# A change to a kernel

A Trainium2 kernel in raw Bass. Each change is traced through the code before it is run; then its result is given, and at the end why.

## The inputs

From the reference program:

~~~python
kernel_name = 'mk_prb_d1_jaxref_r4_fb2474'
_drawn_inputs = setup_inputs
def setup_inputs(seed: int=0):
    np.random.seed(seed)
    _w = jnp.asarray
    def _L0_attn_setup():
        import jax, jax.numpy as jnp
        import numpy as np
        B, S, E = (2, 512, 256)
        H, D = (16, 64)
        def _attention(q, k, v):
            dtype = q.dtype
            logits = jnp.einsum('bqhd,bkhd->bhqk', q.astype(jnp.float32), k.astype(jnp.float32))
            logits = logits / jnp.sqrt(jnp.float32(q.shape[-1]))
            mask = jnp.tril(jnp.ones((q.shape[1], q.shape[1]), dtype=jnp.bool_))
            neg = jnp.asarray(-0.7 * jnp.finfo(logits.dtype).max, dtype=logits.dtype)
            logits = jnp.where(mask, logits, neg)
            probs = jax.nn.softmax(logits, axis=-1).astype(dtype)
            return jnp.einsum('bhqk,bkhd->bqhd', probs, v)
        key = jax.random.key(seed)
        k1, k2, k3 = jax.random.split(key, 3)
        x = jax.random.normal(k1, (B, S, E), dtype=jnp.float32)
        w_qkv = jax.random.normal(k2, (E, H, 3 * D), dtype=jnp.float32) * 0.01
        w_out = jax.random.normal(k3, (H, D, E), dtype=jnp.float32) * 0.01
        return {'x': x, 'w_qkv': w_qkv, 'w_out': w_out}
    _L0_attn_in = _L0_attn_setup()
    def _L0_ffn_setup():
        import jax, jax.numpy as jnp
        import numpy as np
        E = 8
        K = 2
        CAP_FACTOR = 1.0
        key = jax.random.key(seed)
        k0, k1, k2, k3 = jax.random.split(key, 4)
        B, S, M, H = (4, 512, 256, 1024)
        x = jax.random.normal(k0, (B, S, M), jnp.float32)
        wg = jax.random.normal(k1, (M, E), jnp.float32) * 0.02
        w1 = jax.random.normal(k2, (E, M, H), jnp.float32) * 0.02
        b1 = jnp.zeros((E, H), jnp.float32)
        w2 = jax.random.normal(k3, (E, H, M), jnp.float32) * 0.02
        b2 = jnp.zeros((E, M), jnp.float32)
        return {'x': x, 'wg': wg, 'w1': w1, 'b1': b1, 'w2': w2, 'b2': b2}
    _L0_ffn_in = _L0_ffn_setup()
    _d = {'L0_attn_x': _L0_attn_in['x'], 'L0_attn_w_qkv': _L0_attn_in['w_qkv'], 'L0_attn_w_out': _L0_attn_in['w_out'], 'L0_ffn_wg': _L0_ffn_in['wg'], 'L0_ffn_w1': _L0_ffn_in['w1'], 'L0_ffn_b1': _L0_ffn_in['b1'], 'L0_ffn_w2': _L0_ffn_in['w2'], 'L0_ffn_b2': _L0_ffn_in['b2']}
    _x0 = _d['L0_attn_x']
    _d['L0_attn_x'] = jax.random.normal(jax.random.fold_in(jax.random.key(seed), 1), (8, 1024, 256), dtype=_x0.dtype)
    del _x0
    return _d
def setup_inputs(seed=0):
    import zlib
    import numpy as np
    out = dict(_drawn_inputs(seed))
    spreads = {'L0_ffn_b1': (0.0, 0.308), 'L0_ffn_b2': (0.0, 0.1)}
    factors = {'L0_attn_w_qkv': 8.0, 'L0_attn_w_out': 8.0}
    for name, (base, spread) in spreads.items():
        noise = np.random.default_rng([zlib.crc32(name.encode()), seed]).standard_normal(out[name].shape)
        drawn = base * np.exp(spread * noise) if base else spread * noise
        out[name] = jnp.asarray(drawn.astype(out[name].dtype))
    for name, factor in factors.items():
        out[name] = (out[name] * factor).astype(out[name].dtype)
    return out
~~~

## The kernel

This version passes the check below. Parts that the changes do not touch are left out, as marked.

~~~python
from contextlib import ExitStack
import numpy as np
import concourse.bass as bass
from concourse import mybir
F32, F32R, BF16 = mybir.dt.float32, mybir.dt.float32r, mybir.dt.bfloat16
U32 = mybir.dt.uint32
ALU, ACT, AX = mybir.AluOpType, mybir.ActivationFunctionType, mybir.AxisListType
P = 128
BATCH, SEQ, MODEL = 8, 1024, 256
TOKENS = BATCH * SEQ
TILES = TOKENS // P
MC = MODEL // P
HEADS, HDIM = 16, 64
PAIRS = HEADS // 2
QT = SEQ // P
EXPERTS, TOPK, HIDDEN = 8, 2, 1024
CAP = TOPK * TOKENS // EXPERTS
SLOTS = EXPERTS * CAP
HC = HIDDEN // P
# ... lines 20 to 22 left out
class Count:
    def __init__(self, sem, per, start=0):
        self.sem, self.per, self.start = sem, per, start
    def at(self, n, k):
        return n * self.per + (self.start + k)
def apart(eng, sem):
    eng.sem_inc(sem, 1)
def constants(nc, ctx):
# ... lines 31 to 33 left out
    with ExitStack() as tmp:
        s_set, s_done = (tmp.enter_context(nc.semaphore(n)) for n in ("s_const_set", "s_const"))
# ... lines 36 to 47 left out
def layernorm_and_router(nc, k, x, wg, xn_dram, logits):
    UT, RING = 4, 4
# ... lines 50 to 56 left out
    with ExitStack() as c:
        sb = lambda n, s, d=F32: c.enter_context(nc.sbuf_tensor(n, s, d))
        ps = lambda n, s: c.enter_context(nc.psum_tensor(n, s, F32))
        sem = lambda n: c.enter_context(nc.semaphore(n))
        two = lambda f: [f(i) for i in range(2)]
        x4 = [sb(f"x4_{i}", [P, UT, MODEL]) for i in range(RING)]
        xn4 = [sb(f"xn4_{i}", [P, UT, MODEL]) for i in range(RING)]
        xT = two(lambda i: sb(f"xT_{i}", [P, UT * MC, P]))
# ... lines 65 to 75 left out
        s_wg, s_wz, s_eps, s_apart = sem("s_wg"), sem("s_wz"), sem("s_eps"), sem("s_apart_ln")
# ... lines 77 to 105 left out
        def _(e):
# ... lines 107 to 110 left out
            e.dma_start(wg_sb[:, :, 0:EXPERTS], wg.rearrange("(c p) n -> p c n", p=P)).then_inc(s_wg, 16)
# ... lines 112 to 127 left out
        def _(e):
# ... lines 129 to 138 left out
            def invert(n, h):
# ... lines 140 to 146 left out
                step(e.scalar_tensor_tensor(sq[:], mv[h][:, :, 1], EPS, sq[:], ALU.add, ALU.mult), 3)
                step(e.tensor_scalar(sq[:], sq[:], -0.5, 1.5, ALU.mult, ALU.add), 4)
                step(e.tensor_tensor(rstd[h][:], guess[:], sq[:], ALU.mult), 5)
# ... lines 150 to 158 left out
            def body(i, first, last):
# ... lines 160 to 174 left out
        def _(e):
            def body(i, first, last):
                for q in range(RING):
                    u = i * RING + q
                    e.wait_ge(refine.sem, refine.at(2 * i + q // CU, 5))
                    apart(e, s_apart)
                    if not first:
                        e.wait_ge(out_[q].sem, out_[q].at(i - 1, 16))
                        apart(e, s_apart)
                        e.wait_ge(tr.sem, tr.at(u - RING, 1))
                        apart(e, s_apart)
# ... lines 186 to 188 left out
        def _(e):
            e.wait_ge(s_eps, 1)
            def sqrt(n, h):
                e.wait_ge(aggr.sem, aggr.at(n, 1))
                e.activation(root[h][:], mv[h][:, :, 1], ACT.Sqrt, bias=eps[:, 0:1]).then_inc(rooted.sem, 1)
            def take(u, b):
                e.wait_ge(lg.sem, lg.at(u, 1))
                e.activation(lT[b][:], pL[b][:], ACT.Copy).then_inc(lgc.sem, 1)
            def keep(u, b):
                e.wait_ge(gt.sem, gt.at(u, 1))
                apart(e, s_apart)
                e.activation(logits[:, bass.ds(u * UT, UT), :], pG[b][:, :, 0:EXPERTS], ACT.Copy).then_inc(gtc.sem, 1)
            def body(i, first, last):
                for q in range(RING):
                    u, b = i * RING + q, q % 2
                    if q % CU == 0 and not (last and q >= CU):
# ... lines 205 to 208 left out
                    for h in range(2):
                        ins = e.activation(xT[b][:, 4 * h:4 * h + 4, :].rearrange("p a b -> p (a b)"), pT[b][:, h, :], ACT.Copy)
# ... lines 211 to 218 left out
        def _(e):
# ... lines 220 to 232 left out
            def product(u, b, first):
# ... lines 234 to 236 left out
                for m in range(MC):
                    for t in range(UT):
                        ins = e.matmul(pL[b][t * COLS:(t + 1) * COLS, :], wg_sb[:, m, :], xT[b][:, t * MC + m, :],
# ... lines 240 to 246 left out
            def body(i, first, last):
                for q in range(RING):
                    u = i * RING + q
                    if not (first and q == 0):
                        product(u - 1, (q + 1) % 2, first and q < 3)
                    transposes(u, q, first and q < 2)
                    if not (first and q == 0):
                        turn(u - 1, (q + 1) % 2, first and q < 3)
# ... lines 255 to 261 stand in the diff
        sb = lambda n, s, d=F32: c.enter_context(nc.sbuf_tensor(n, s, d))
        sem = lambda n: c.enter_context(nc.semaphore(n))
        two = lambda f: [f(i) for i in range(2)]
        shape = [P, TILES, E]
        choices = [P, TOPK, TILES]
# ... lines 267 to 273 left out
        part = two(lambda i: sb(f"part{i}", choices, U32))
        token = sb("token", [P, TILES])
        GT = 2
        GROUPS, MARKS, RING = TILES // GT, GT * TOPK, 4
# ... lines 278 to 283 left out
        pD, pN = (c.enter_context(nc.psum_tensor(n, [P, TOPK, E, TILES], F32)) for n in ("pD", "pN"))
        pS = c.enter_context(nc.psum_tensor("pS", [P, SLOT_TILES], F32))
        s_iota, s_chain, s_exp, s_hot, s_cnt, s_max = (
            sem(n) for n in ("s_iota", "s_chain", "s_exp", "s_hot", "s_cnt", "s_max"))
        s_apart = two(lambda i: sem(f"s_apart_route{i}"))
# ... lines 289 to 292 left out
        block = c.enter_context(nc.Block())
        wide = lambda t: t.rearrange("p (t o) -> p t o", o=1).to_broadcast(shape)
        @block.sync
        def _(e):
            prefetch(e)
        @block.gpsimd
        def _(e):
# ... lines 300 to 303 left out
            biases(e)
        @block.vector
        def _(e):
# ... lines 307 to 312 left out
            chain(e.tensor_reduce(mx[:], logits[:], AX.X, ALU.max))
            e.tensor_tensor(w[:], logits[:], wide(mx[:]), ALU.subtract).then_inc(s_max, 1)
# ... lines 315 to 317 left out
            chain(e.tensor_tensor(score[:], ex[:], wide(mx[:]), ALU.mult))
            e.wait_ge(s_iota, 1)
            for j in range(TOPK):
                chain(e.tensor_reduce(top[:, j, :], score[:], AX.X, ALU.max))
                chain(e.tensor_tensor(w[:], score[:], wide(top[:, j, :]), ALU.is_equal))
                chain(e.tensor_tensor(w[:], w[:], ramp[:], ALU.mult))
                chain(e.tensor_reduce(down[:, j, :], w[:], AX.X, ALU.max))
                e.tensor_tensor(hot[:, j], w[:], wide(down[:, j, :]), ALU.is_equal).then_inc(s_hot, 1)
                if j == 0:
                    e.wait_ge(s_hot, 1)
                    chain(e.scalar_tensor_tensor(score[:], hot[:, j], -4.0, score[:], ALU.mult, ALU.add))
            chain(e.tensor_tensor(tot[:], top[:, 0, :], top[:, 1, :], ALU.add))
            chain(e.reciprocal(mx[:], tot[:]))
            for j in range(TOPK):
                e.tensor_tensor(top[:, j, :], top[:, j, :], mx[:], ALU.mult)
# ... lines 333 to 339 left out
            for j in range(TOPK):
                ins = e.tensor_tensor(rank[:, j], rank[:, j], hot[:, j].rearrange("p t e -> p e t"), ALU.mult)
# ... lines 342 to 344 left out
            chain(e.tensor_tensor(pos[:], pos[:], val[:], ALU.mult))
            chain(e.scalar_tensor_tensor(col[:], down[:], -float(CAP), pos[:], ALU.mult, ALU.add))
            row = pick[:, :, 0:TOPK].rearrange("p t j -> p j t")
            chain(e.tensor_scalar(row, col[:], float(E * CAP), None, ALU.add))
            e.tensor_tensor(pick[:, :, TOPK:].bitcast(F32).rearrange("p t j -> p j t"), top[:], val[:], ALU.mult)
            e.tensor_scalar(part[0][:], row, P - 1, None, ALU.bitwise_and)
            chain(e.tensor_scalar(part[1][:], row, P.bit_length() - 1, None, ALU.logical_shift_right))
            e.tensor_copy(slot_low[:].rearrange("p t j -> p j t"), part[0][:])
            chain(e.tensor_copy(high[:], part[1][:]))
            chain(e.scalar_tensor_tensor(high[:], high[:], 1.0, val[:], ALU.add, ALU.mult))
            chain(e.tensor_scalar(slot_high[:].rearrange("p t j -> p j t"), high[:], 1.0, None, ALU.subtract))
            def marks(i, first):
                for b in range(RING):
                    g = RING * i + b
                    if not first:
                        e.wait_ge(added.sem, added.at(g - RING, 1))
                        apart(e, s_apart[0])
                    for slot, at, done_ in ((slot_high, at_high, high_), (slot_low, at_low, low_)):
                        e.tensor_tensor(at[b][:], column[:], slot[:, bass.ds(g * GT, GT), :].rearrange("p t (j o) -> p (t j) o", o=1).to_broadcast([P, MARKS, P]),
# ... lines 364 to 366 left out
            with e.Fori(1, GROUPS // RING) as i:
                marks(i, False)
            e.wait_ge(added.sem, added.at(GROUPS - 1, 1))
            e.tensor_copy(slot_token[:], pS[:])
        @block.scalar
# ... lines 372 to 378 stand in the diff
                    g = RING * i + b
                    if not first:
                        e.wait_ge(added.sem, added.at(g - RING, 1))
                        apart(e, s_apart[1])
                    e.wait_ge(high_.sem, high_.at(g, 1))
                    apart(e, s_apart[1])
                    for t in range(GT):
                        ms = slice(t * TOPK, (t + 1) * TOPK)
                        ins = e.activation(put[b][:, ms, :], at_high[b][:, ms, :], ACT.Copy,
                                           scale=token[:, bass.ds(g * GT + t, 1)])
# ... lines 389 to 393 left out
        def _(e):
            for j in range(TOPK):
                e.wait_ge(s_hot, j + 1)
                flat = lambda t: t[:, j].rearrange("p e t -> p (e t)")
                by_expert = hot[:, j].rearrange("p t e -> p e t")
                e.matmul(flat(pD), k["below"][:], by_expert, start=True, stop=True)
                ins = e.matmul(flat(pN), k["ones"][:], by_expert, start=True, stop=True)
            ins.then_inc(s_cnt, 1)
            def add(i, first, last):
                for b in range(RING):
# ... lines 404 to 406 left out
                    for m in range(MARKS):
                        ins = e.matmul(pS[:], at_low[b][:, m, :], put[b][:, m, :], start=(first and b == 0 and m == 0),
                                       stop=(last and b == RING - 1 and m == MARKS - 1))
                    ins.then_inc(added.sem, 1)
            add(0, True, False)
            with e.Fori(1, GROUPS // RING - 1) as i:
                add(i, False, False)
# ... lines 414 to 437 stand in the diff
        sb = lambda n, s, d=F32: ctx.enter_context(nc.sbuf_tensor(n, s, d))
        sem = lambda n: ctx.enter_context(nc.semaphore(n))
        self.wr = sb("wr", [P, MC * 2, 2 * HDIM])
        self.wh, self.wl = (sb(f"w{n}", [P, MC * 2, 2 * HDIM], F32R) for n in "hl")
        self.wvr = sb("wvr", [P, MC, 4, HDIM])
        self.wvh, self.wvl = (sb(f"wv{n}", [P, MC, 4 * HDIM], F32R) for n in "hl")
        self.late = sb("late", [P, SEQ], BF16)
        self.per = SEQ // MODEL
# ... lines 446 to 448 left out
        self.xnv = xn_dram.rearrange("(t p) m -> t p m", p=P)
        self.raw_q = self.wr[:, :, 0:HDIM]
        self.wr_ = [self.wr[:, 2 * m:2 * m + 2].rearrange("p h (k d) -> p k h d", k=2) for m in range(MC)]
        self.wh_, self.wl_ = ([w[:, 2 * m:2 * m + 2].rearrange("p k (h d) -> p k h d", h=2) for m in range(MC)]
                              for w in (self.wh, self.wl))
        self.s_w, self.s_whi, self.s_wlo, self.s_late = (sem(f"s_start_{n}") for n in ("w", "whi", "wlo", "late"))
        self.s_xn = [sem(f"s_start_xn{i}") for i in range(len(self.pr))]
        self.s_yst = [sem(f"s_yst{i}") for i in range(4)]
    def load(self, e):
        for m in range(MC):
            e.dma_start(self.wr[:, 2 * m:2 * m + 2], self.wv[0][:, m, :, 0:2 * HDIM]).then_inc(self.s_w, 16)
            e.dma_start(self.wvr[:, m], self.wvv[0][:, m, :, 2 * HDIM:]).then_inc(self.s_w, 16)
        for i, room in enumerate(self.pr):
            n = min(self.per, self.TILES - self.per * i)
            e.dma_start(room[:, 0:n * MODEL].rearrange("p (t m) -> p t m", m=MODEL),
                        self.xnv[self.per * i:self.per * i + n].rearrange("t p m -> p t m")).then_inc(self.s_xn[i], 16)
    def split(self, e):
        flat = lambda w: w.rearrange("p a b -> p (a b)")
        e.memset(self.late[:], 0.0).then_inc(self.s_late, 1)
        e.wait_ge(self.s_late, 1)
        e.affine_select(self.late[:, SEQ - P:], self.late[:, SEQ - P:], [[-1, P]], ALU.is_ge, -MASKED, base=0,
                        channel_multiplier=1).then_inc(self.s_late, 1)
        e.wait_ge(self.s_w, 64)
        e.tensor_scalar(self.raw_q, self.raw_q, -QSCALE, 1.0, ALU.mult, ALU.mult).then_inc(self.s_whi, 1)
        for m in range(MC):
            e.tensor_scalar(self.wvh[:, m], flat(self.wvr[:, m]), 1.0, 1.0, ALU.mult, ALU.mult).then_inc(self.s_whi, 1)
        e.wait_ge(self.s_whi, 1 + MC)
        for m in range(MC):
            e.tensor_scalar(self.wh_[m], self.wr_[m], 1.0, 1.0, ALU.mult, ALU.mult).then_inc(self.s_whi, 1)
        e.wait_ge(self.s_whi, 1 + 2 * MC)
        for m in range(MC):
# ... lines 480 to 486 stand in the diff
    GT = GS // P
    with ExitStack() as c:
        sb = lambda n, s, d=F32: c.enter_context(nc.sbuf_tensor(n, s, d))
        ps = lambda n, s: c.enter_context(nc.psum_tensor(n, s, F32))
        sem = lambda n: c.enter_context(nc.semaphore(n))
# ... lines 492 to 508 stand in the diff
        pY = two(lambda i: ps(f"pY{i}", [P, MODEL]))
# ... lines 510 to 526 stand in the diff
        block = c.enter_context(nc.Block())
        NE = EXPERTS // 2
        row = lambda v, e: v[bass.ds(e, 1)]
        def loop(eng, body):
            body(0, True, False)
# ... lines 532 to 545 stand in the diff
                for par in range(2):
# ... lines 547 to 565 stand in the diff
                            if first and par == 0 and g == 0:
                                continue
# ... lines 568 to 573 stand in the diff
                e.dma_start(yv_d[(GROUPS - 1) * GT + t], yb[t][:]).then_inc(yst[t].sem, 16)
        @block.gpsimd
        def _(e):
            def gather(sg, half, q, first=False):
                if not first:
                    e.wait_ge(gat[q].sem, gat[q].at(half - 1, 16 * GT))
                    apart(e, s_apart[0])
                    e.wait_ge(tX.sem, tX.at(sg - 2, 1))
                    apart(e, s_apart[0])
                e.tensor_copy(idx[q][:], slot_token[:, bass.ds(sg * GT, GT)]).then_inc(staged.sem, 1)
                e.wait_ge(staged.sem, staged.at(sg, 1))
                apart(e, s_apart[0])
# ... lines 586 to 597 stand in the diff
                for par in range(2):
                    x = 2 * i + par
                    for g in range(PER):
# ... lines 601 to 609 stand in the diff
        def _(e):
# ... lines 611 to 646 stand in the diff
            rows(0, 0, 0, True)
            e.wait_ge(s_b1c0, 1)
            def body(i, first, last):
                for par in range(2):
                    x = 2 * i + par
                    for g in range(PER):
                        sg = PER * x + g
# ... lines 654 to 665 stand in the diff
            loop(e, body)
            for t in range(GT):
# ... lines 668 to 683 stand in the diff
                    e.wait_ge(s_b1c0, 1)
                    e.activation(b1c[par][:], b1T[:, bass.ds(x * HC, HC)], ACT.Copy).then_inc(bias.sem, 1)
# ... lines 686 to 715 stand in the diff
                    e.wait_ge(yst[t].sem, yst[t].at(sg - 1, 16))
# ... lines 717 to 725 stand in the diff
                    for g in range(PER):
# ... lines 727 to 741 stand in the diff
def attention_and_sum(nc, k, x, xn_dram, w_qkv, w_out, pick, y_dram, out, start):
    UNITS = BATCH * PAIRS
    STEPS, LAG, RING = 2 * QT, 6, 8
    HALF = 512
# ... lines 746 to 783 left out
        def at(self, n, name):
            return self.value[n, name]
    with ExitStack() as c:
        sb = lambda n, s, d=F32: c.enter_context(nc.sbuf_tensor(n, s, d))
        ps = lambda n, s: c.enter_context(nc.psum_tensor(n, s, F32))
        sem = lambda n: c.enter_context(nc.semaphore(n))
        two = lambda f: [f(i) for i in range(2)]
        qh, ql, kh, kl = (two(lambda i: sb(f"{n}{i}", [P, SEQ], F32R)) for n in ("qh", "ql", "kh", "kl"))
        vv = two(lambda i: sb(f"vv{i}", [P, QT, VW]))
# ... lines 793 to 799 left out
        oh, ol = (two(lambda i: sb(f"o{n}{i}", [P, GQ], F32R)) for n in "hl")
        xnh, xnl = (sb(f"xn{n}", [P, 2 * QT, MC, P], F32R) for n in "hl")
        xnt = sb("xnt", [P, MODEL])
        wr, wh, wl, wvr, wvh, wvl = start.wr, start.wh, start.wl, start.wvr, start.wvh, start.wvl
        woh, wol = (sb(f"wo{n}", [P, PAIRS, MODEL], F32R) for n in "hl")
        res = sb("res", [P, QT, MODEL])
        yg = two(lambda j: sb(f"yg{j}", [P, MODEL]))
        sel = sb("sel", [P, 4], U32)
        S = two(lambda i: ps(f"S{i}", [P, SEQ]))
        T = two(lambda i: ps(f"T{i}", [P, HALF]))
# ... lines 810 to 813 left out
        flat = lambda t: t.rearrange("p a b -> p (a b)")
        xv, outv = (t.rearrange("b (t p) m -> p b t m", p=P) for t in (x, out))
        xnv = xn_dram.rearrange("(t p) m -> t p m", p=P)
# ... lines 817 to 822 left out
        with ExitStack() as pre:
            psem = lambda n: pre.enter_context(nc.semaphore(n))
            s_tr, s_hi, s_lo = (psem(n) for n in ("s_ptr", "s_phi", "s_plo"))
            CT = start.per
            raw_xn = [pr[t // CT][:, t % CT * MODEL:(t % CT + 1) * MODEL] for t in range(AHEAD)]
            bank = [T[0], T[1], W0, S[0]]
            block = pre.enter_context(nc.Block())
# ... lines 830 to 842 left out
            def _(e):
                for t in range(AHEAD):
                    e.wait_ge(s_tr, t + 1)
                    e.activation(flat(xnh[:, t]), bank[t % 4][:, 0:MODEL], ACT.Copy).then_inc(s_hi, 1)
            @block.vector
            def _(e):
                for t in range(AHEAD):
                    e.wait_ge(s_hi, t + 1)
                    e.tensor_tensor(flat(xnl[:, t]), bank[t % 4][:, 0:MODEL], flat(xnh[:, t]).bitcast(F32),
                                    ALU.subtract).then_inc(s_lo, 1)
# ... lines 853 to 861 left out
        kept = two(lambda i: Count(sem(f"s_kept{i}"), CHUNKS // 2))
# ... lines 863 to 870 left out
        wload, wvload = Count(sem("s_wload_a"), 32), Count(sem("s_wvload"), 32)
        wscaled = Count(sem("s_wscaled"), 1)
        whi, wlo = (Count(sem(f"s_{n}_a"), MC) for n in ("whi", "wlo"))
# ... lines 874 to 893 left out
        before = lambda n, s, d: (n, s - d) if s >= d else (n - 1, s - d + STEPS)
# ... lines 895 to 900 left out
        def _(e):
            def load_w(m):
                for c_ in range(MC):
                    e.dma_start(wr[:, 2 * c_:2 * c_ + 2], wv[m % PAIRS][:, c_, :, 0:2 * HDIM]).then_inc(wload.sem, 16)
# ... lines 905 to 922 left out
            e.wait_ge(wlo.sem, wlo.at(0, MC))
            load_w(2)
            for n in range(UNITS):
# ... lines 926 to 943 left out
                if n + 3 < UNITS:
                    e.wait_ge(wlo.sem, wlo.at(n + 1, MC))
# ... lines 946 to 961 left out
        def _(e):
            def project(n, name):
                W, f, of_k = work_bank(name), int(name[1]) // 2, int(name[1]) % 2
                t0 = ((n + 1) // PAIRS) % 2 * QT + f * HT
                if name == "p0" and n >= 0:
                    e.wait_ge(wlo.sem, wlo.at(n, MC))
# ... lines 968 to 974 left out
            def values_of(n, name):
# ... lines 976 to 980 left out
                for t in range(2):
                    terms = [(xs, ws, m) for m in range(MC) for xs, ws in ((xnh, wvh), (xnh, wvl), (xnl, wvh))]
# ... lines 983 to 992 left out
            def out_project(n, name):
# ... lines 994 to 998 left out
                for t in range(2):
                    ts_ = slice(t * P, (t + 1) * P)
# ... lines 1001 to 1023 left out
            def scores(n, i):
# ... lines 1025 to 1040 left out
                terms = [(qh, kh), (qh, kl), (ql, kh)]
                for a, b in zip(cuts, cuts[1:]):
                    for j, (t, u) in enumerate(terms):
                        for h in range(2):
                            hs = slice(h * HDIM, (h + 1) * HDIM)
# ... lines 1046 to 1059 left out
            def values(n, g, part):
# ... lines 1061 to 1074 left out
                for kt in range(PART * part, min(PART * (part + 1), KT)):
                    a = P if kt == KT - 1 else 0
                    for h in range(2):
                        hs = slice(h * HDIM, (h + 1) * HDIM)
# ... lines 1079 to 1111 left out
        def _(e):
# ... lines 1113 to 1117 left out
            def work(n, name):
# ... lines 1119 to 1127 left out
                else:
                    f, hi = int(name[1]) // 2, (qh, kh)[int(name[1]) % 2]
                    ins = e.activation(hi[(n + 1) % 2][:, f * HALF:(f + 1) * HALF], W, ACT.Copy)
                ins.then_inc(act.sem, 1)
            def group(n, g):
# ... lines 1133 to 1137 left out
                e.activation(oh[g % 2][:], O[:], ACT.Copy).then_inc(ohi.sem, 1)
# ... lines 1139 to 1156 left out
        def _(e):
# ... lines 1158 to 1204 left out
            def group(n, g):
                e.wait_ge(ohi.sem, ohi.at(n, g + 1))
                e.tensor_tensor(ol[g % 2][:], O[:], oh[g % 2][:].bitcast(F32), ALU.subtract).then_inc(olo.sem, 1)
# ... lines 1208 to 1214 left out
            for n, s in ALL + END:
# ... lines 1216 to 1218 left out
                if (n, s) == (0, 2):
                    e.wait_ge(s_wohi, 1)
                    e.tensor_tensor(wol[:], wo_raw, woh[:].bitcast(F32), ALU.subtract).then_inc(s_wolo, 1)
# ... lines 1222 to 1235 left out
        def _(e):
            def split_w(m):
                e.wait_ge(wload.sem, wload.at(m, 32))
                e.tensor_scalar(raw_q, raw_q, -QSCALE, 1.0, ALU.mult, ALU.mult).then_inc(wscaled.sem, 1)
                e.wait_ge(wscaled.sem, wscaled.at(m, 1))
                e.wait_ge(filled.sem, filled.at(m - 1, "p3"))
                for c_ in range(MC):
                    e.tensor_scalar(wh_[c_], wr_[c_], 1.0, 1.0, ALU.mult, ALU.mult).then_inc(whi.sem, 1)
                e.wait_ge(whi.sem, whi.at(m, MC))
                for c_ in range(MC):
                    e.tensor_tensor(wl_[c_], wr_[c_], wh_[c_].bitcast(F32), ALU.subtract).then_inc(wlo.sem, 1)
            def split_wv(m):
                e.wait_ge(wvload.sem, wvload.at(m, 32))
                e.wait_ge(filled.sem, filled.at(2 * m, "v1"))
                for c_ in range(MC):
                    e.tensor_scalar(wvh[:, c_], flat(wvr[:, c_]), 1.0, 1.0, ALU.mult, ALU.mult).then_inc(wvhi.sem, 1)
                e.wait_ge(wvhi.sem, wvhi.at(m, MC))
                for c_ in range(MC):
                    e.tensor_tensor(wvl[:, c_], flat(wvr[:, c_]), wvh[:, c_].bitcast(F32), ALU.subtract).then_inc(wvlo.sem, 1)
# ... lines 1255 to 1260 left out
            def choose(m):
                if m > 0:
                    e.wait_ge(summed.sem, summed.at(m - 1, 1))
                e.tensor_copy(sel[:], pick[:, m, :]).then_inc(picked.sem, 1)
            def fetch(m, j):
# ... lines 1266 to 1269 left out
                e.indirect_dma_start(yg[j][:], None, y_dram,
                                     bass.IndirectOffsetOnAxis(ap=sel[:, j:j + 1], axis=0)).then_inc(ygot.sem, 16)
            def weigh(m):
                e.wait_ge(ygot.sem, ygot.at(m, 32))
                for j in range(TOPK):
                    ins = e.tensor_scalar(yg[j][:], yg[j][:], sel[:, 2 + j:3 + j].bitcast(F32), 1.0, ALU.mult, ALU.mult)
# ... lines 1276 to 1285 left out
            e.tensor_scalar(woh[:], wo_raw, 1.0, 1.0, ALU.mult, ALU.mult).then_inc(s_wohi, 1)
            split_w(0)
            for n, s in ALL:
                i = slot(n, s)
                e.wait_ge(recip.sem, recip.at(n, s // 2 + 1))
                e.tensor_scalar(pr[i][:, 0:width(s)], pr[i][:, 0:width(s)], rinv[:, i:i + 1], 1.0,
                                ALU.mult, ALU.mult).then_inc(scaled.sem, 1)
# ... lines 1293 to 1314 left out
def program(nc, x, w_qkv, w_out, wg, w1, b1, w2, b2, out):
    xn_dram = nc.dram_tensor("xn", (TOKENS, MODEL), F32).ap()
    y_dram = nc.dram_tensor("y", (SLOTS, MODEL), F32).ap()
    with ExitStack() as c:
        k = constants(nc, c)
        pick = c.enter_context(nc.sbuf_tensor("pick", [P, TILES, 4], U32))
# ... lines 1321 to 1331 stand in the diff
def kernel(**inputs):
    import concourse.bacc as bacc
    from concourse.bass_utils import run_bass_kernel_spmd
    nc = bacc.Bacc("TRN2", target_bir_lowering=False, num_devices=1)
    arrays, args = {}, []
# ... lines 1337 to 1340 left out
    out = nc.dram_tensor("out", (BATCH, SEQ, MODEL), F32, kind="ExternalOutput").ap()
# ... lines 1342 to 1344 left out
~~~

## The check

Each version is built for the chip and then run in the instruction-level simulator with its race detector on. The run must end, and the outputs must be finite and agree with the reference within bounds. A version can fail by a data race, a semaphore race, a deadlock, NaN or inf, wrong values, a read of memory that it has not written, or a refusal by the build. The simulator fills memory that was never written with NaN and refuses most reads of bytes that still belong to an earlier tile.

## Change 1, to the kernel above

~~~diff
--- before.py
+++ after.py
@@ -255,7 +255,7 @@
             rounds(e, body, False)
             product(UNITS - 1, 1, False)
             turn(UNITS - 1, 1, False)
-def route(nc, k, logits, pick, slot_token, prefetch, biases, round_first):
+def route(nc, k, logits, pick, slot_token, prefetch, biases):
     E = EXPERTS
     SLOT_TILES = SLOTS // P
     with ExitStack() as c:
@@ -372,7 +372,6 @@
         def _(e):
             e.wait_ge(s_max, 1)
             e.activation(ex[:].rearrange("p a b -> p (a b)"), w[:].rearrange("p a b -> p (a b)"), ACT.Exp).then_inc(s_exp, 1)
-            round_first(e)
             e.wait_ge(s_iota, 2)
             def puts(i, first):
                 for b in range(RING):
@@ -414,24 +413,18 @@
             add(GROUPS // RING - 1, False, True)
 def weight_loads(nc, ctx, w1, b1, w2):
     sb = lambda n, s, d=F32: ctx.enter_context(nc.sbuf_tensor(n, s, d))
-    t = {"w1r": sb("w1r", [P, MC, HIDDEN]), "w2r": sb("w2r", [P, HC, MODEL]), "b1r": sb("b1r", [EXPERTS * HC, P]),
-         "w1h0": sb("w1h0", [P, MC, HIDDEN], F32R), "w2h0": sb("w2h0", [P, HC, MODEL], F32R),
+    t = {"w1": sb("w1_0", [P, MC, HIDDEN]), "w2": sb("w2_0", [P, HC, MODEL]), "b1r": sb("b1r", [EXPERTS * HC, P]),
          "rows": ctx.enter_context(nc.sbuf_tensor("rows", [P, 1], U32)),
-         **{n: ctx.enter_context(nc.semaphore(n)) for n in ("s_wload", "s_b1", "s_whi", "s_rows")}}
+         **{n: ctx.enter_context(nc.semaphore(n)) for n in ("s_wload", "s_b1", "s_rows")}}
     def first(e):
-        e.dma_start(t["w1r"][:], w1[0].rearrange("(c p) h -> p c h", p=P)).then_inc(t["s_wload"], 16)
-        e.dma_start(t["w2r"][:], w2[0].rearrange("(c p) m -> p c m", p=P)).then_inc(t["s_wload"], 16)
-    def round_first(e):
-        e.wait_ge(t["s_wload"], 32)
-        flat = lambda x: x[:].rearrange("p a b -> p (a b)")
-        for j in (1, 2):
-            e.activation(flat(t[f"w{j}h0"]), flat(t[f"w{j}r"]), ACT.Copy).then_inc(t["s_whi"], 1)
+        e.dma_start(t["w1"][:], w1[0].rearrange("(c p) h -> p c h", p=P)).then_inc(t["s_wload"], 16)
+        e.dma_start(t["w2"][:], w2[0].rearrange("(c p) m -> p c m", p=P)).then_inc(t["s_wload"], 16)
     def biases(e):
         e.iota(t["rows"][:], [[0, 1]], base=0, channel_multiplier=1).then_inc(t["s_rows"], 1)
         e.wait_ge(t["s_rows"], 1)
         e.indirect_dma_start(t["b1r"][:], None, b1.rearrange("e (h p) -> (e h) p", p=P),
                              bass.IndirectOffsetOnAxis(ap=t["rows"][0:EXPERTS * HC, 0:1], axis=0)).then_inc(t["s_b1"], 16)
-    return t, first, biases, round_first
+    return t, first, biases
 class Start:
     TILES = QT + 1
     def __init__(self, nc, ctx, w_qkv, xn_dram):
@@ -480,7 +473,7 @@
             e.tensor_tensor(self.wl_[m], self.wr_[m], self.wh_[m].bitcast(F32), ALU.subtract).then_inc(self.s_wlo, 1)
         for m in range(MC):
             e.tensor_tensor(self.wvl[:, m], flat(self.wvr[:, m]), self.wvh[:, m].bitcast(F32), ALU.subtract).then_inc(self.s_wlo, 1)
-def experts(nc, k, xn_dram, slot_token, raw, w1, w2, b2, y_dram, start_of_next):
+def experts(nc, k, xn_dram, slot_token, raw, w1_dram, w2_dram, b2, y_dram, start_of_next):
     GS = 512
     GROUPS = SLOTS // GS
     PER = CAP // GS
@@ -492,17 +485,14 @@
         two = lambda f: [f(i) for i in range(2)]
         idx = two(lambda i: sb(f"idx{i}", [P, GT], U32))
         xg = two(lambda i: sb(f"xg{i}", [P, GT, MODEL]))
-        xh = two(lambda i: sb(f"xh{i}", [P, MC, GS], F32R))
-        xl = two(lambda i: sb(f"xl{i}", [P, MC, GS], F32R))
-        w1r, w2r, b1r, s_b1 = raw["w1r"], raw["w2r"], raw["b1r"], raw["s_b1"]
-        w1h, w2h = [raw["w1h0"], sb("w1h1", [P, MC, HIDDEN], F32R)], [raw["w2h0"], sb("w2h1", [P, HC, MODEL], F32R)]
-        w1l, w2l = two(lambda i: sb(f"w1l{i}", [P, MC, HIDDEN], F32R)), two(lambda i: sb(f"w2l{i}", [P, HC, MODEL], F32R))
+        xT = two(lambda i: sb(f"xT{i}", [P, MC, GS]))
+        b1r, s_b1 = raw["b1r"], raw["s_b1"]
+        w1 = [raw["w1"], sb("w1_1", [P, MC, HIDDEN])]
+        w2 = [raw["w2"], sb("w2_1", [P, HC, MODEL])]
         b1T = sb("b1T", [P, EXPERTS * HC])
         b1c = two(lambda i: sb(f"b1c{i}", [P, HC]))
         b2c = two(lambda i: sb(f"b2c{i}", [P, MODEL]))
-        h32 = two(lambda i: sb(f"h32_{i}", [P, GS]))
-        hh = two(lambda i: sb(f"hh{i}", [P, HC, GS], F32R))
-        hl = two(lambda i: sb(f"hl{i}", [P, HC, GS], F32R))
+        hT = two(lambda i: sb(f"hT{i}", [P, HC, GS]))
         yb = [sb(f"yb{i}", [P, MODEL]) for i in range(GT)]
         pX = two(lambda i: ps(f"pX{i}", [P, GS]))
         pH = [ps(f"pH{i}", [P, GS]) for i in range(4)]
@@ -510,17 +500,13 @@
         s_b1t, s_b1c0 = sem("s_b1t"), sem("s_b1c0")
         s_apart = two(lambda i: sem(f"s_apart_ffn{i}"))
         wload = Count(raw["s_wload"], 48)
-        whi = Count(raw["s_whi"], 2)
-        wlo = Count(sem("s_wlo"), 2)
         bias = Count(sem("s_bias"), 1)
         staged = Count(sem("s_staged"), 1)
         gat = two(lambda i: Count(sem(f"s_gat{i}"), 16 * GT))
         tX = Count(sem("s_tX"), 1)
-        xhi, xlo = Count(sem("s_xhi"), 1), Count(sem("s_xlo"), 1)
+        xt = Count(sem("s_xt"), 1)
         fH = Count(sem("s_fH"), HC)
         rl = Count(sem("s_rl"), HC)
-        hhi = Count(sem("s_hhi"), HC)
-        hlo = Count(sem("s_hlo"), HC)
         fY = Count(sem("s_fY"), GT)
         yv = Count(sem("s_yv"), GT)
         yst = [Count(s, 16) for s in start_of_next.s_yst]
@@ -532,14 +518,14 @@
             with eng.Fori(1, NE - 1) as i:
                 body(i, False, False)
             body(NE - 1, False, True)
-        w1v = w1.rearrange("e (c p) h -> e p c h", p=P)
-        w2v = w2.rearrange("e (c p) m -> e p c m", p=P)
+        w1v = w1_dram.rearrange("e (c p) h -> e p c h", p=P)
+        w2v = w2_dram.rearrange("e (c p) m -> e p c m", p=P)
         yv_d = y_dram.rearrange("(s p) m -> s p m", p=P)
         @block.sync
         def _(e):
             def load_w(x, q):
-                e.dma_start(w1r[:], row(w1v, x).rearrange("e p c h -> (e p) c h")).then_inc(wload.sem, 16)
-                e.dma_start(w2r[:], row(w2v, x).rearrange("e p c h -> (e p) c h")).then_inc(wload.sem, 16)
+                e.dma_start(w1[q][:], row(w1v, x).rearrange("e p c h -> (e p) c h")).then_inc(wload.sem, 16)
+                e.dma_start(w2[q][:], row(w2v, x).rearrange("e p c h -> (e p) c h")).then_inc(wload.sem, 16)
                 e.dma_start(b2c[q][:], row(b2, x).to_broadcast([P, MODEL])).then_inc(wload.sem, 16)
             e.dma_start(b2c[0][:], b2[0:1].to_broadcast([P, MODEL])).then_inc(wload.sem, 16)
             def body(i, first, last):
@@ -547,19 +533,10 @@
                     x = 2 * i + par
                     for g in range(PER):
                         sg, q = PER * x + g, g % 2
-                        if g == 0 and not (last and par == 1):
-                            e.wait_ge(wlo.sem, wlo.at(x, 2))
-                            if first and par == 0:
+                        if first and par == 0 and g == 0:
+                            for b in range(2):
                                 apart(e, s_apart[1])
-                                e.wait_ge(wload.sem, wload.at(0, 48))
-                                for b in range(2):
-                                    apart(e, s_apart[1])
-                                    e.wait_ge(gat[b].sem, gat[b].at(0, 16 * GT))
-                            else:
-                                apart(e, s_apart[1])
-                                e.wait_ge(yv.sem, yv.at(sg, 0))
-                            apart(e, s_apart[1])
-                            load_w(x + 1, 1 - par)
+                                e.wait_ge(gat[b].sem, gat[b].at(0, 16 * GT))
                         if last and par == 1 and g == 1:
                             start_of_next.load(e)
                         for t in range(GT):
@@ -568,6 +545,9 @@
                             e.wait_ge(yv.sem, yv.at(sg - 1, t + 1))
                             apart(e, s_apart[1])
                             e.dma_start(row(yv_d, (sg - 1) * GT + t).rearrange("s p m -> (s p) m"), yb[t][:]).then_inc(yst[t].sem, 16)
+                        if g == 0 and not (last and par == 1):
+                            apart(e, s_apart[1])
+                            load_w(x + 1, 1 - par)
             loop(e, body)
             for t in range(GT):
                 e.wait_ge(yv.sem, yv.at(GROUPS - 1, t + 1))
@@ -586,12 +566,6 @@
                 for t in range(GT):
                     e.indirect_dma_start(xg[q][:, t, :], None, xn_dram,
                                          bass.IndirectOffsetOnAxis(ap=idx[q][:, t:t + 1], axis=0)).then_inc(gat[q].sem, 16)
-            def split(x, q):
-                e.wait_ge(wload.sem, wload.at(x, 48))
-                apart(e, s_apart[0])
-                for raw, hi in ((w1r, w1h[q]), (w2r, w2h[q])):
-                    e.tensor_scalar(hi[:].rearrange("p a b -> p (a b)"), raw[:].rearrange("p a b -> p (a b)"), 1.0, 1.0,
-                                    ALU.mult, ALU.mult).then_inc(whi.sem, 1)
             gather(0, 0, 0, True)
             gather(1, 0, 1, True)
             def body(i, first, last):
@@ -601,9 +575,6 @@
                         sg = PER * x + g
                         if not (last and par == 1 and g >= PER - 2):
                             gather(sg + 2, i * PER + (par * PER + g) // 2 + 1, g % 2)
-                        if g == 1 and not (last and par == 1):
-                            e.wait_ge(fY.sem, fY.at(sg - 1, 0))
-                            split(x + 1, 1 - par)
             loop(e, body)
             start_of_next.split(e)
         @block.tensor
@@ -611,36 +582,28 @@
             def rows(sg, half, q, first=False):
                 e.wait_ge(gat[q].sem, gat[q].at(half, 16 * GT))
                 if not first:
-                    e.wait_ge(xhi.sem, xhi.at(sg - 1, 1))
-                    e.wait_ge(xlo.sem, xlo.at(sg - 1, 1))
+                    e.wait_ge(xt.sem, xt.at(sg - 1, 1))
                 for m in range(MC):
                     for t in range(GT):
                         ins = e.transpose(pX[m][:, t * P:(t + 1) * P], xg[q][:, t, m * P:(m + 1) * P], k["ident"][:])
                 ins.then_inc(tX.sem, 1)
             def up(sg, par, q, hc, first):
                 if hc == 0:
-                    e.wait_ge(xhi.sem, xhi.at(sg, 1))
-                    e.wait_ge(xlo.sem, xlo.at(sg, 1))
+                    e.wait_ge(xt.sem, xt.at(sg, 1))
                 if not (first and hc < 4):
                     e.wait_ge(rl.sem, rl.at(sg, hc - 3))
                 ws = slice(hc * P, (hc + 1) * P)
-                terms = [(w1h, xh), (w1h, xl), (w1l, xh)]
-                n = 0
                 for m in range(MC):
-                    for w, xx in terms:
-                        ins = e.matmul(pH[hc % 4][:], w[par][:, m, ws], xx[q][:, m, :], start=(n == 0), stop=(n == 3 * MC - 1))
-                        n += 1
+                    ins = e.matmul(pH[hc % 4][:], w1[par][:, m, ws], xT[q][:, m, :], start=(m == 0), stop=(m == MC - 1))
                 ins.then_inc(fH.sem, 1)
             def down(sg, par, q, t, first):
                 if t == 0:
-                    e.wait_ge(hlo.sem, hlo.at(sg, HC))
+                    e.wait_ge(rl.sem, rl.at(sg, HC))
                 if not (first and t < 2):
                     e.wait_ge(yv.sem, yv.at(sg, t - 1))
                 ts_ = slice(t * P, (t + 1) * P)
                 for hc in range(HC):
-                    for n, (hs, ws) in enumerate(((hh, w2h), (hh, w2l), (hl, w2h))):
-                        ins = e.matmul(pY[t % 2][:], hs[q][:, hc, ts_], ws[par][:, hc, :],
-                                       start=(hc == 0 and n == 0), stop=(hc == HC - 1 and n == 2))
+                    ins = e.matmul(pY[t % 2][:], hT[q][:, hc, ts_], w2[par][:, hc, :], start=(hc == 0), stop=(hc == HC - 1))
                 ins.then_inc(fY.sem, 1)
             e.wait_ge(s_b1, 16)
             e.transpose(pY[0][:, 0:EXPERTS * HC], b1r[:], k["ident"][0:EXPERTS * HC, 0:EXPERTS * HC]).then_inc(s_b1t, 1)
@@ -654,12 +617,10 @@
                         start = first and par == 0 and g == 0
                         for hc in range(HC):
                             if g == 0 and hc == 0:
-                                e.wait_ge(wlo.sem, wlo.at(x, 1))
+                                e.wait_ge(wload.sem, wload.at(x, 48))
                             up(sg, par, g % 2, hc, start)
                             if hc == 2 and not (last and par == 1 and g == PER - 1):
                                 rows(sg + 1, i * PER + (par * PER + g + 1) // 2, (g + 1) % 2)
-                            if g == 1 and hc == 1:
-                                e.wait_ge(wlo.sem, wlo.at(x, 2))
                             if hc % 2 and not start:
                                 down(sg - 1, par if g else 1 - par, (g + 1) % 2, hc // 2,
                                      first and par == 0 and g == 1)
@@ -668,16 +629,8 @@
                 down(GROUPS - 1, 1, 1, t, False)
         @block.scalar
         def _(e):
-            def rows(sg, q, first=False):
-                e.wait_ge(tX.sem, tX.at(sg, 1))
-                if not first:
-                    e.wait_ge(fH.sem, fH.at(sg - 2, HC))
-                for m in range(MC):
-                    ins = e.activation(xh[q][:, m, :], pX[m][:], ACT.Copy)
-                ins.then_inc(xhi.sem, 1)
             e.wait_ge(s_b1t, 1)
             e.activation(b1T[:], pY[0][:, 0:EXPERTS * HC], ACT.Copy).then_inc(s_b1c0, 1)
-            rows(0, 0, True)
             def body(i, first, last):
                 for par in range(2):
                     x = 2 * i + par
@@ -686,30 +639,21 @@
                     e.wait_ge(bias.sem, bias.at(x, 1))
                     for g in range(PER):
                         sg, q = PER * x + g, g % 2
-                        start = first and par == 0 and g == 0
                         for hc in range(HC):
                             e.wait_ge(fH.sem, fH.at(sg, hc + 1))
-                            if not (start and hc < 2):
-                                e.wait_ge(hlo.sem, hlo.at(sg, hc - 1))
-                            e.activation(h32[hc % 2][:], pH[hc % 4][:], ACT.Relu, bias=b1c[par][:, hc:hc + 1]).then_inc(rl.sem, 1)
-                            e.wait_ge(rl.sem, rl.at(sg, hc + 1))
                             if hc == 0 and not (first and par == 0 and g < 2):
                                 e.wait_ge(fY.sem, fY.at(sg - 2, GT))
-                            e.activation(hh[q][:, hc, :], h32[hc % 2][:], ACT.Copy).then_inc(hhi.sem, 1)
-                            if hc == 2 and not (last and par == 1 and g == PER - 1):
-                                rows(sg + 1, (g + 1) % 2, start)
+                            e.activation(hT[q][:, hc, :], pH[hc % 4][:], ACT.Relu, bias=b1c[par][:, hc:hc + 1]).then_inc(rl.sem, 1)
             loop(e, body)
         @block.vector
         def _(e):
-            def rows(sg, q):
-                e.wait_ge(xhi.sem, xhi.at(sg, 1))
+            def rows(sg, q, first=False):
+                e.wait_ge(tX.sem, tX.at(sg, 1))
+                if not first:
+                    e.wait_ge(fH.sem, fH.at(sg - 2, HC))
                 for m in range(MC):
-                    ins = e.tensor_tensor(xl[q][:, m, :], pX[m][:], xh[q][:, m, :].bitcast(F32), ALU.subtract)
-                ins.then_inc(xlo.sem, 1)
-            def split(x, q, j):
-                raw, hi, lo = ((w1r, w1h[q], w1l[q]), (w2r, w2h[q], w2l[q]))[j]
-                e.wait_ge(whi.sem, whi.at(x, j + 1))
-                e.tensor_tensor(lo[:], raw[:], hi[:].bitcast(F32), ALU.subtract).then_inc(wlo.sem, 1)
+                    ins = e.tensor_copy(xT[q][:, m, :], pX[m][:])
+                ins.then_inc(xt.sem, 1)
             def down(sg, par, t, first):
                 e.wait_ge(fY.sem, fY.at(sg, t + 1))
                 if not first:
@@ -717,9 +661,7 @@
                 if first and t == 0:
                     e.wait_ge(wload.sem, wload.at(0, 48))
                 e.tensor_tensor(yb[t][:], pY[t % 2][:], b2c[par][:], ALU.add).then_inc(yv.sem, 1)
-            split(0, 0, 0)
-            split(0, 0, 1)
-            rows(0, 0)
+            rows(0, 0, True)
             def body(i, first, last):
                 for par in range(2):
                     x = 2 * i + par
@@ -727,15 +669,10 @@
                         sg, q = PER * x + g, g % 2
                         start = first and par == 0 and g == 0
                         for hc in range(HC):
-                            e.wait_ge(hhi.sem, hhi.at(sg, hc + 1))
-                            e.tensor_tensor(hl[q][:, hc, :], h32[hc % 2][:], hh[q][:, hc, :].bitcast(F32),
-                                            ALU.subtract).then_inc(hlo.sem, 1)
                             if hc == 2 and not (last and par == 1 and g == PER - 1):
-                                rows(sg + 1, (g + 1) % 2)
+                                rows(sg + 1, (g + 1) % 2, start)
                             if hc % 2 and not start:
                                 down(sg - 1, par if g else 1 - par, hc // 2, first and par == 0 and g == 1)
-                            if g == 2 and hc in (4, 6) and not (last and par == 1):
-                                split(x + 1, 1 - par, hc // 2 - 2)
             loop(e, body)
             for t in range(GT):
                 down(GROUPS - 1, 1, t, False)
@@ -1321,11 +1258,11 @@
         start = Start(nc, c, w_qkv, xn_dram)
         with ExitStack() as c1:
             slot_token = c1.enter_context(nc.sbuf_tensor("slot_token", [P, SLOTS // P], U32))
-            raw, first_weights, biases, round_first = weight_loads(nc, c1, w1, b1, w2)
+            raw, first_weights, biases = weight_loads(nc, c1, w1, b1, w2)
             with ExitStack() as c2:
                 logits = c2.enter_context(nc.sbuf_tensor("logits", [P, TILES, EXPERTS], F32))
                 layernorm_and_router(nc, k, x, wg, xn_dram, logits)
-                route(nc, k, logits, pick, slot_token, first_weights, biases, round_first)
+                route(nc, k, logits, pick, slot_token, first_weights, biases)
             experts(nc, k, xn_dram, slot_token, raw, w1, w2, b2, y_dram, start)
         attention_and_sum(nc, k, x, xn_dram, w_qkv, w_out, pick, y_dram, out, start)
 _INS = ["L0_attn_x", "L0_attn_w_qkv", "L0_attn_w_out", "L0_ffn_wg", "L0_ffn_w1", "L0_ffn_b1", "L0_ffn_w2", "L0_ffn_b2"]
~~~

### Trace

**Step 1. The hunks in order.**
- `route`: the `round_first` argument and the scalar call are gone, so the scalar `wait_ge(s_wload, 32)` goes too.
- `weight_loads`: raw buffers become `w1_0` and `w2_0`. `w1h0`, `w2h0` and `s_whi` are gone.
- `experts`, buffers: `xh/xl` become `xT`, `h32/hh/hl` become `hT`, and the weights become F32 pairs `w1[0..1]`, `w2[0..1]`.
- Counts: `whi, wlo, xhi, xlo, hhi, hlo` are gone, and `xt` is new.
- Sync: `load_w` writes `w1[q]`, `w2[q]`, `b2c[q]`. It moves behind the store loop, and its waits on `wlo`, `wload` and `yv` are removed.
- GpSimd: `split` and its `wload` and `fY` waits are gone.
- TensorE: one F32 matmul per chunk replaces three F32R ones; the waits become `xt`, `rl`, `wload`.
- ScalarE: relu goes straight from `pH` to `hT`, and the `rows` copy is gone.
- VectorE: `rows` copies `pX` to `xT`, and the splits are gone.
- `program`: the plumbing matches, three values returned and three taken.

**Step 2. Operands, names and space.** The matmuls take F32 from SBUF on both sides, with 512 output columns in `pH` (one 2 KiB bank) and 256 in `pY`. `e.tensor_copy(xT[q][:, m, :], pX[m][:])` is VectorE reading PSUM and writing SBUF, which is legal. The parameters are now `w1_dram` and `w2_dram`, and both views use them, so the local lists do not shadow the DRAM tensors. Each w1 buffer is 2·1024·4 = 8 KiB per partition and each w2 buffer 8·256·4 = 8 KiB. Two of each remain where there were more, so space shrinks.

**Step 3. `xT`.** Is it overwritten too early? PER = 2048/512 = 4 and GROUPS = 32. Vector `rows(0)` waits for `tX` = 1 and fills `xT[0]`. In group 0 at hc 2, `rows(1, 1, True)` fills `xT[1]`, which is unused. In group 1, `rows(2)` waits `fH.at(0, 8)`, so every up matmul of group 0 has finished with `xT[0]`. The last call, for group 31, waits for `fH.at(29, 8)`. Tensor `rows(sg+1)` rewrites `pX` only after `xt.at(sg, 1)`, and `up` waits for the same count before reading. This pair is closed.

**Step 4. `hT` and `pH`.** For sg = 2, hc = 0 the scalar waits `fY.at(0, GT)` before writing `hT[0]`; later hc values follow on the same queue. Groups 0 and 1 use fresh buffers. Down of sg waits `rl.at(sg, HC)`. For `pH`, hc = 4 waits `rl.at(sg, 1)`, and hc = 0 of group 1 waits `rl.at(1, -3)` = 5, the release of bank 0. Both are ordered.

**Step 5. `b1c`, with the scalar's own `rl` waits gone.** The write for x = 2 goes into `b1c[0]`, last read by relus of group 3. By then the scalar has waited `fY.at(5, GT)` in group 7. Down of group 5 follows `rl.at(5, 8)`, which lies past those relus. The removed waits leave nothing open there.

**Step 6. Weight buffer reuse in the middle.** At x = 1, g = 0, sg = 4, sync waits `yv.at(3, t+1)` for t = 0..3 and then runs `load_w(2, 0)`. Expert 0's last readers are the up and down of group 3 and the additions from `b2c[0]`. `yv` of (3, 3) follows all of them. For the last trip, x = 7 issues no load. The buffers are safe.

**Step 7. The counter in the middle.** Can increments for x + 1 meet the wait for x? In group 4x the tensor waits `wload.at(x, 48)` before `up` at hc 0, and runs `down(4x-1, t=0)` after that. Sync needs the `yv` of those downs before `load_w(x+1)`. The wait for x therefore precedes the next 48 increments from x = 1 on.

**Step 8. The counter in the first trip.** For x = 0 the 48 comes from the two route loads (32) and from `e.dma_start(b2c[0][:], b2[0:1]...)` (16). Sync then enters `body(0, True, False)`, par 0, g 0. It waits only on `gat[0]` and `gat[1]` at 16·GT = 64. All four t iterations `continue`. Next comes `load_w(1, 1)`, three DMAs adding 48 to the same semaphore.

Does anything make 48 complete before them? The old `e.wait_ge(wload.sem, wload.at(0, 48))` on sync stood exactly there and is removed. The gathers behind `gat` are issued from GpSimd and depend on `slot_token` and `xn_dram`, not on `wload`. GpSimd's `split`, which also waited, is gone. The tensor's `wait_ge(wload.sem, 48)` and the vector's, in `down` with first and t == 0, are on other queues, and sync waits for neither before issuing.

Can sharing one queue settle it? The Trainium skill's DMA engine page says completion is not FIFO per issuing engine, and that two DMAs in flight on one semaphore can satisfy a wait before the first has landed. So 32 plus a mixture of increments of the `b2c[0]` and `w1[1]` loads can give 48 while `b2c[0]` is still landing.

**Step 9. Who reads on that basis.** Vector `down(0, 0, 0, True)` waits for 48 and reads `b2c[0]`. The tensor waits for 48 and reads `w1[0]`. The route loads have had no explicit wait of their own in the printed code since `round_first` left; whether a block's end covers them is not printed. Even if it does, the 16 increments of the `b2c[0]` load remain interchangeable with those of `load_w(1, 1)`. The wait at 48 can thus be met by different increments. The buffers of the new load differ from those of expert 0, so the first offence is in the count; an unordered `b2c[0]` read is its consequence.

**Step 10. Deadlock.** In group 1 the tensor's order is up 0, up 1, down(0, 0), up 2, rows(2), and the vector serves down(0, 0) at hc 1 and rows at hc 2. Sync's `load_w(2, 0)` depends only on group 3's results, which need nothing of expert 2. No cycle appears. The tail `start_of_next.split` waits `s_w` = 64, all four loads, as before.

**Step 11. Weighing.** Data buffers, PSUM turns, capacity and progress hold up. The fault is at expert 0: six DMA completions feed `s_wload`, with no wait at 48 between the b2 load and the three loads of expert 1, while two engines wait for exactly 48. It exists on every schedule as a missing order, whatever values the simulator would produce. The forecast is a semaphore race on `s_wload`, ahead of a possible data race on `b2c[0]`.

Verdict before the run: it fails with a semaphore race (chance of passing: 8 in 100).

### Result

The version failed with a semaphore race.

~~~text
SemaphoreRace: SP (I-1377) increments semaphore 113:s_wload from 48 to 64 and is not ordered after PE (I-2533)'s wait for it >= 48, which can be met by SP (I-953) (incremented it to 16), SP (I-954) (incremented it to 32), SP (I-1371) (incremented it to 48) and also by SP (I-954) (incremented it to 32), SP (I-1371) (incremented it to 48) and this update: on hardware the wait may pass after either.
~~~

## Trying a fix

Step 8 finds it. SP I-953 and I-954 are the route loads, I-1371 the `b2c[0]` load, I-1377 the first load of `load_w(1, 1)`, raising `s_wload` from 48 to 64 without order after PE I-2533's wait. The removed sync wait for 48 must return.

~~~diff
--- before.py
+++ after.py
@@ -535,4 +535,5 @@
                         sg, q = PER * x + g, g % 2
                         if first and par == 0 and g == 0:
+                            e.wait_ge(wload.sem, wload.at(0, 48))
                             for b in range(2):
                                 apart(e, s_apart[1])
~~~

With sync waiting for 48 first, every increment of `load_w(1, 1)` follows all three that the PE and vector waits count. For x = 1 onward, the `yv` waits already put each load after the PE wait for its predecessor. The wait needs only DMAs already issued, so no deadlock arises, and no space is added. The main remaining risk is a buffer race or wrong value hidden behind the first message; steps 3 to 7 speak against the race. Chance of passing: 88 in 100.

The patched version read memory that it had not written, or went out of bounds.

~~~text
RuntimeError: Attempt to read data for sbuf tensor yb3 (id: 102) accessed memory that's potentially conflicting with
  - squares (line 725, 
~~~

### A second try, on top of the first

The first fault is gone: no `s_wload` message remains, and another fault shows. A read of `yb3` meets bytes that also belong to `squares`. The message is cut after line 725, which in the patched file is the `sb` helper of `attention_and_sum`, so `squares` is likely a buffer of that phase. In `experts`, `yb[t]` is read last by the four tail stores on sync. They wait for `yv`, but nothing printed there waits for their own `yst`, so the block can end with them in flight. Shrinking the buffers before `yb` moved it; its new bytes are likely written earlier in attention than its old ones. The repair must finish all four stores before those bytes are handed on. Waiting for `yst[t].at(GROUPS - 1, 16)` = 31·16 + 16 = 512 does so without fixing a layout.

~~~diff
--- before.py
+++ after.py
@@ -554,4 +554,6 @@
                 e.wait_ge(yv.sem, yv.at(GROUPS - 1, t + 1))
                 e.dma_start(yv_d[(GROUPS - 1) * GT + t], yb[t][:]).then_inc(yst[t].sem, 16)
+            for t in range(GT):
+                e.wait_ge(yst[t].sem, yst[t].at(GROUPS - 1, 16))
         @block.gpsimd
         def _(e):
~~~

Each `yst` semaphore gets 32 stores of 16, so 512 is reached exactly and the waits cannot hang. All four stores then finish before sync leaves the block, provided that the block's end holds the other engines, as the handover of other buffers already needs. No space is added. The remaining risk is another overlap that the changed layout exposes, or a numerical difference, since this run stopped before the outputs were compared. Chance of passing: 85 in 100.

The patched version passed the check.

The passing run confirms that both waits together clear the check; it does not show `squares`'s allocation, which try 2 placed by guessing at left-out lines, and a chip was not tried. The patch cures both faults. It gives up issuing expert 1's loads before expert 0's have landed, and the overlap of the last four stores with the start of attention. The F32 rewrite stays whole.

## Why change 1 failed

The rule for the first fault is in the Trainium skill's page on DMA: completion is not FIFO per issuing engine, and DMAs in flight on one semaphore can fill each other's count. Where a wait counts only DMA increments, as here, an increment that it does not count is safe only when ordered after that wait or after the increments it counts. In the passing kernel `e.wait_ge(wload.sem, wload.at(0, 48))` on sync gave the second order. A chip could otherwise read weights or biases that have not landed (not run).

The second fault has its own rule: a store reads its SBUF source until it completes, so a later phase's compute may write the bytes of `yb` only after a wait that covers the store's completion. A wait for `yv` shows that the data is ready to be stored, not that the store has read it. The kernel before the change printed no such wait at the block's end either and still passed; the changed layout likely exposed the missing order, but the lines that allocate and write `squares` are not printed.

The trace in hindsight. The forecast named the first fault rightly. Step 8 decided it: after "All four t iterations `continue`" it found no order between the 48 and `load_w(1, 1)`. Step 9 left the end of the route block open and leaned on `b2c[0]`; the message's second set counts the `b2c[0]` load and leaves out the `w1[0]` load, whose data TensorE reads. The possible data race on `b2c[0]` was not reported, and in the patched version sync waits for 48 before it issues the loads that could stand in for that one.

The trace did not foresee the second fault. Step 2 noted that "space shrinks" but did not ask which buffers move, and step 11's claim that the data buffers hold up was false: it did not examine the tail stores out of `yb`, still in flight when the block can end.

To carry over. When a change removes waits and lets loads for two stages share one DMA semaphore, check for every trip, the first one included, that every wait for the earlier count, or the increments it counts, come before the next DMA on that semaphore. When a change resizes or moves buffers, check that every DMA still reading one has been waited for before a later phase writes its bytes.
